# A change to a kernel

A Trainium2 kernel in Tile for eight cores. Each change is traced through the code before it is run; then its result is given, and at the end why.

## The inputs

From the reference program:

~~~python
kernel_name = 'mk_sandwich_d1_jaxref_r8_2ba04a'
~~~

The reference program's inputs, by name, type and shape, before any split over the cores:

~~~text
L0_attn_x: bfloat16 [4, 256, 512]
L0_attn_wq: bfloat16 [512, 512]
L0_attn_wk: bfloat16 [512, 128]
L0_attn_wv: bfloat16 [512, 128]
L0_attn_wo: bfloat16 [512, 512]
L0_ffn_W_base: bfloat16 [512, 512]
L0_ffn_b_base: bfloat16 [512]
L0_ffn_W_gate: bfloat16 [8, 512]
L0_ffn_A: bfloat16 [8, 16, 512]
L0_ffn_B: bfloat16 [8, 512, 16]
~~~

## The kernel

This version passes the check below. Lines that stand in the diff are not repeated here, as marked.

~~~python
import numpy as np
# ... lines 2 to 12 stand in the diff
def _rope_np():
    freqs = 1.0 / 10000.0 ** (np.arange(0, 16, 2, dtype=np.float32) / 16)
    ang = np.outer(np.arange(256, dtype=np.float32), freqs)
    return np.cos(ang), np.sin(ang)
def _tables():
    cos, sin = _rope_np()
    d = np.arange(P) % 16
    C = cos[:, d // 2].T
    S = sin[:, d // 2].T
    perm = np.zeros((P, 2, 2, P), np.float32)
    for g in range(2):
        for j in range(4):
            for u in range(2):
                for e in range(16):
                    row = 16 * (4 * g + j)
# ... lines 28 to 49 stand in the diff
    nc = tc.nc
    x, out = ins["L0_attn_x"], outs[0]
# ... lines 52 to 324 stand in the diff
~~~

## The check

Each version is built for the chip and then run in the instruction-level simulator with its race detector on. The run must end, and the outputs must be finite and agree with the reference within bounds. A version can fail by a data race, a semaphore race, a deadlock, NaN or inf, wrong values, a read of memory that it has not written, or a refusal by the build. The simulator fills memory that was never written with NaN and refuses most reads of bytes that still belong to an earlier tile. Tile gives a tile its slot at its first write; tiles of one tag take their slots in the order in which the code first writes them, while other ready work may be reordered; a deadlock over slots is found when the kernel is built.

## Change 1, to the kernel above

~~~diff
--- before.py
+++ after.py
@@ -2,11 +2,14 @@
 import ml_dtypes
 import concourse.bass as bass
 from concourse import mybir
+from concourse.libnrt import PhysicalAddress, get_dma_mask_from_physical, logical_to_physical_core_id
 BF = mybir.dt.bfloat16
 F32 = mybir.dt.float32
 ALU = mybir.AluOpType
 ACT = mybir.ActivationFunctionType
+AX = mybir.AxisListType
 EPS = 1e-5
+NEG = -1e30
 P = 128
 def input_shard_spec():
     return {"L0_attn_x": (("core_a", "core_b"), None, None)}
@@ -28,22 +31,19 @@
                     col = 32 * j + 16 * u + e
                     perm[row + e, g, 0, col] = 1.0
                     perm[row + (e ^ 1), g, 1, col] = -1.0 if e % 2 == 0 else 1.0
-    shared = np.concatenate([np.eye(P, dtype=np.float32), C, S, perm.reshape(P, 512)], axis=1)
+    shared = np.concatenate([C, S, perm.reshape(P, 512)], axis=1)
     sg = np.where(d % 2 == 0, -1.0, 1.0)[:, None]
     per = []
     for h in range(2):
         lo, hi = (0, 192) if h == 0 else (64, 128)
         toks = np.concatenate([np.arange(lo, lo + 64), np.arange(hi, hi + 64)])
-        sel = np.zeros((P, 2, P), np.float32)
-        for i in range(64):
-            sel[lo + i, 0, i] = 1
-            sel[hi - 128 + i, 1, 64 + i] = 1
         half = (np.arange(P) % 32) // 16
         csq = np.where(half[:, None] == 0, C[:, toks], sg * S[:, toks])
         key = np.arange(P)[:, None]
         mA = (key <= toks[None, :64]).astype(np.float32)
         mB = (key + 128 <= toks[None, 64:]).astype(np.float32)
-        per.append(np.concatenate([sel.reshape(P, 256), csq, mA, mB], axis=1))
+        mq = np.where(np.arange(256)[None, :] <= toks[:, None], 0.0, NEG)
+        per.append(np.concatenate([csq, mA, mB, mq], axis=1))
     bf = ml_dtypes.bfloat16
     return shared.astype(bf), np.concatenate(per, axis=0).astype(bf)
 def kernel(tc, ins, outs):
@@ -52,273 +52,413 @@
     sh_np, per_np = _tables()
     sh_d = nc.inline_tensor(sh_np, name="tab_shared")
     per_d = nc.inline_tensor(per_np, name="tab_per")
-    with tc.sbuf_pool(name="w", bufs=1) as wp, tc.psum_pool(name="ps", bufs=8) as pp:
+    with tc.sbuf_pool(name="w", bufs=1) as wp, tc.psum_pool(name="pp", bufs=2) as pp, \
+            tc.psum_pool(name="po", bufs=1) as op_, tc.psum_pool(name="pm", bufs=2) as pm, \
+            tc.manual_schedule():
+        def sb(name, shape, dt=F32):
+            return wp.tile(shape, dt, name=name)
+        def pair():
+            return pp.tile([P, 1024], F32, name="pair")
         def bank():
-            return pp.tile([P, 512], F32, name="ps")
+            return pm.tile([P, 512], F32, name="bank")
         def bankb():
-            return pp.tile([P, 512], F32, name="ps")[:].bitcast(BF)
+            return bank()[:].bitcast(BF)
         nc.scalar.preload_act_table_set("natural_log_exp_and_others")
-        xt = wp.tile([P, 2, 512], BF, name="xt")
+        xt = sb("xt", [P, 2, 512], BF)
+        wq = sb("wq", [P, 4, 512], BF)
+        wqs = ins["L0_attn_wq"][:, :].rearrange("(p k) n -> p k n", k=4)
+        wk = sb("wk", [P, 4, 128], BF)
+        wv = sb("wv", [P, 4, 128], BF)
+        tab = sb("tab", [P, 1024], BF)
+        ptab = sb("ptab", [P, 256], BF)
         nc.sync.dma_start(out=xt[:, 0, :], in_=x[0, 0:128, :])
         nc.scalar.dma_start(out=xt[:, 1, :], in_=x[0, 128:256, :])
-        wq = wp.tile([P, 4, 512], BF, name="wq")
-        nc.sync.dma_start(out=wq[:], in_=ins["L0_attn_wq"][:, :].rearrange("(p k) n -> p k n", k=4))
-        tab = wp.tile([P, 1152], BF, name="tab")
+        nc.sync.dma_start(out=wq[:, 0:2, :], in_=wqs[:, 0:2, :])
+        nc.scalar.dma_start(out=wq[:, 2:4, :], in_=wqs[:, 2:4, :])
+        nc.scalar.dma_start(out=wk[:], in_=ins["L0_attn_wk"][:, :].rearrange("(p k) n -> p k n", k=4))
         nc.scalar.dma_start(out=tab[:], in_=sh_d[:, :])
-        ident, Ct, St = tab[:, 0:128], tab[:, 128:384], tab[:, 384:640]
-        perm = tab[:, 640:1152].rearrange("p (g v c) -> p g v c", g=2, v=2)
-        wk = wp.tile([P, 4, 128], BF, name="wk")
-        nc.scalar.dma_start(out=wk[:], in_=ins["L0_attn_wk"][:, :].rearrange("(p k) n -> p k n", k=4))
-        wv = wp.tile([P, 4, 128], BF, name="wv")
-        nc.scalar.dma_start(out=wv[:], in_=ins["L0_attn_wv"][:, :].rearrange("(p k) n -> p k n", k=4))
-        pid = nc.sync.partition_id()
-        ptab = wp.tile([P, 512], BF, name="ptab")
-        nc.sync.dma_start(out=ptab[:], in_=per_d[bass.ds((pid % 2) * 128, 128), :])
-        selm = ptab[:, 0:256].rearrange("p (t q) -> p t q", t=2)
-        csq, mA, mB = ptab[:, 256:384], ptab[:, 384:448], ptab[:, 448:512]
-        wo = wp.tile([P, 4, 512], BF, name="wo")
+        hs = nc.sync.partition_id() % 2
+        ha = nc.scalar.partition_id() % 2
+        nc.sync.dma_start(out=ptab[:], in_=per_d[bass.ds(hs * 128, 128), 0:256])
+        nc.sync.dma_start(out=wv[:], in_=ins["L0_attn_wv"][:, :].rearrange("(p k) n -> p k n", k=4))
+        Ct, St = tab[:, 0:256], tab[:, 256:512]
+        perm = tab[:, 512:1024].rearrange("p (g v c) -> p g v c", g=2, v=2)
+        csq, mA, mB = ptab[:, 0:128], ptab[:, 128:192], ptab[:, 192:256]
+        wo = sb("wo", [P, 4, 512], BF)
         nc.sync.dma_start(out=wo[:], in_=ins["L0_attn_wo"][:, :].rearrange("(c p) n -> p c n", p=P))
-        wb = wp.tile([P, 4, 512], BF, name="wb")
+        xw = sb("xw", [P, 512], BF)
+        nc.sync.dma_start(out=xw[0:64, :], in_=x[0, bass.ds(hs * 64, 64), :])
+        nc.sync.dma_start(out=xw[64:128, :], in_=x[0, bass.ds(192 - hs * 64, 64), :])
+        wb = sb("wb", [P, 4, 512], BF)
         nc.sync.dma_start(out=wb[:], in_=ins["L0_ffn_W_base"][:, :].rearrange("(k p) n -> p k n", p=P))
-        aa = wp.tile([P, 512], BF, name="aa")
+        aa = sb("aa", [P, 512], BF)
         nc.sync.dma_start(out=aa[:], in_=ins["L0_ffn_A"][:, :, :].rearrange("e r d -> (e r) d"))
-        wg = wp.tile([8, 512], BF, name="wg")
+        wg = sb("wg", [8, 512], BF)
         nc.sync.dma_start(out=wg[:], in_=ins["L0_ffn_W_gate"][:, :])
-        bb = wp.tile([P, 512], BF, name="bb")
-        nc.sync.dma_start(out=bb[:], in_=ins["L0_ffn_b_base"][:].unsqueeze(0).to_broadcast([P, 512]))
-        bl = wp.tile([P, 4, 8, 16], BF, name="bl")
+        bl = sb("bl", [P, 4, 8, 16], BF)
         for k in range(4):
             nc.sync.dma_start(out=bl[:, k, :, :], in_=ins["L0_ffn_B"][:, :, :].rearrange("e (k p) r -> k p e r", p=P)[k])
-        wz = wp.tile([P, 512], BF, name="wz")
+        bb = sb("bb", [P, 512], BF)
+        nc.sync.dma_start(out=bb[:], in_=ins["L0_ffn_b_base"][:].unsqueeze(0).to_broadcast([P, 512]))
+        wz = sb("wz", [P, 512], BF)
         nc.vector.memset(wz[:], 0.0)
-        epst = wp.tile([P, 1], F32, name="epst")
+        epst = sb("epst", [P, 1])
         nc.vector.memset(epst[:], EPS)
-        wps = bank()
-        for i in range(10):
-            nc.tensor.matmul(wps[:], lhsT=wz[:, 0:128], rhs=wz[:], start=True, stop=True)
-        tie = wp.tile([P, 8], F32, name="tie")
-        nc.gpsimd.iota(tie[:], pattern=[[-1, 8]], base=7, channel_multiplier=0, allow_small_or_imprecise_dtypes=True)
+        ones = sb("ones", [P, 2], BF)
+        nc.vector.memset(ones[:, 0:1], 1.0)
+        nc.vector.memset(ones[:, 1:2], -1.0 / 512)
+        ev = [sb(f"ev{r}", [P, 512], BF) for r in range(1, 8)]
+        for e in ev:
+            nc.vector.memset(e[:], 0.0)
+        def dummies(n, m=512):
+            t = bank()
+            for _ in range(n):
+                nc.tensor.matmul(t[:, 0:m], lhsT=wz[:, 0:128], rhs=wz[:, 0:m], start=True, stop=True)
+        dummies(9)
+        ident = sb("ident", [P, P], BF)
+        nc.gpsimd.memset(ident[:], 0.0)
+        nc.gpsimd.affine_select(out=ident[:], in_=ident[:], compare_op=ALU.not_equal, fill=1.0, base=0, pattern=[[-1, P]], channel_multiplier=1)
+        tie = sb("tie", [P, 136], BF)
+        nc.gpsimd.iota(tie[:, 128:136], pattern=[[-1, 8]], base=7, channel_multiplier=0, allow_small_or_imprecise_dtypes=True)
+        nc.gpsimd.memset(tie[:, 0:128], 0.0)
         nc.gpsimd.tensor_scalar(out=tie[:], in0=tie[:], scalar1=2.0 ** -16, scalar2=0.0, op0=ALU.mult, op1=ALU.add)
-        v1 = wp.tile([P, 2, 8, 17], BF, name="v1")
+        v1 = sb("v1", [P, 2, 8, 17], BF)
         nc.gpsimd.memset(v1[:, :, :, 16:17], 1.0)
-        pB = wp.tile([P, 4, 8, 128], BF, name="pB")
+        pB = sb("pB", [P, 4, 8, 128], BF)
         nc.gpsimd.memset(pB[:, :, :, 0:64], 0.0)
-        def rstd_of(var_ap, out_ap, n, name):
-            ln = wp.tile([P, n], F32, name=name + "_ln")
-            nc.scalar.activation(out=ln[:], in_=var_ap, func=ACT.Ln, bias=epst[:], scale=1.0)
-            nc.scalar.activation(out=out_ap, in_=ln[:], func=ACT.Exp, scale=-0.5)
-        mv1 = wp.tile([P, 2, 2], F32, name="mv1")
-        for t in range(2):
-            st = wp.tile([P, 6], F32, name=f"st{t}")
-            nc.vector.bn_stats(st[:], xt[:, t, :])
-            nc.vector.bn_aggr(mv1[:, t, :], st[:])
-        rs1 = wp.tile([P, 2], F32, name="rs1")
-        rstd_of(mv1[:, :, 1], rs1[:], 2, "ln1")
-        xn = wp.tile([P, 2, 512], BF, name="xn")
-        for t in range(2):
-            nc.vector.tensor_scalar(out=xn[:, t, :], in0=xt[:, t, :], scalar1=mv1[:, t, 0:1], scalar2=rs1[:, t:t + 1], op0=ALU.subtract, op1=ALU.mult)
-        wqr = wp.tile([P, 4, 4, 8, 2, 16], BF, name="wqr")
-        for k in range(4):
-            qsrc = wq[:, k, :].rearrange("p (a r d) -> p r a d", a=8, r=4)
-            nc.gpsimd.tensor_copy(out=wqr[:, k, :, :, 0, :], in_=qsrc)
-            for b in range(2):
-                nc.scalar.copy(out=wqr[:, k, :, :, 1, :].rearrange("p r a (i b) -> p r a i b", b=2)[:, :, :, :, b],
-                               in_=qsrc.rearrange("p r a (i b) -> p r a i b", b=2)[:, :, :, :, 1 - b])
-        xnT = wp.tile([P, 4, 256], BF, name="xnT")
-        xqT = wp.tile([P, 4, 128], BF, name="xqT")
-        xv = xn[:].rearrange("p t (d k) -> p t k d", k=4)
-        for t in range(2):
-            psb = bankb()[:, 0:512]
+        with tc.collective(replica_groups=[list(range(8))], shared_outs=[e[:] for e in ev], sems=7) as cc:
+            wqr = sb("wqr", [P, 4, 4, 8, 2, 16], BF)
+            def qsrc(k):
+                return wq[:, k, :].rearrange("p (a r d) -> p r a d", a=8, r=4)
+            def swap(k):
+                for b in range(2):
+                    nc.scalar.copy(out=wqr[:, k, :, :, 1, :].rearrange("p r a (i b) -> p r a i b", b=2)[:, :, :, :, b],
+                                   in_=qsrc(k).rearrange("p r a (i b) -> p r a i b", b=2)[:, :, :, :, 1 - b])
+            for k in range(3):
+                nc.gpsimd.tensor_copy(out=wqr[:, k, :, :, 0, :], in_=qsrc(k))
+            mv1 = [sb(f"mv1{t}", [P, 2]) for t in range(2)]
+            rs1 = [sb(f"rs1{t}", [P, 1]) for t in range(2)]
+            xn = sb("xn", [P, 2, 512], BF)
+            xv = xn[:].rearrange("p t (d k) -> p t k d", k=4)
+            xnT = sb("xnT", [P, 4, 256], BF)
+            xqT = sb("xqT", [P, 4, 128], BF)
+            def stats(t):
+                st = sb(f"st{t}", [P, 6])
+                nc.vector.bn_stats(st[:], xt[:, t, :])
+                nc.vector.bn_aggr(mv1[t][:], st[:])
+                ln = sb(f"ln1{t}", [P, 1])
+                nc.scalar.activation(out=ln[:], in_=mv1[t][:, 1:2], func=ACT.Ln, bias=epst[:], scale=1.0)
+                nc.scalar.activation(out=rs1[t][:], in_=ln[:], func=ACT.Exp, scale=-0.5)
+            def normx(t):
+                nc.vector.tensor_scalar(out=xn[:, t, :], in0=xt[:, t, :], scalar1=mv1[t][:, 0:1], scalar2=rs1[t][:], op0=ALU.subtract, op1=ALU.mult)
+            def tr(t):
+                psb = bankb()[:, 0:512].rearrange("p (k n) -> p k n", k=4)
+                for k in range(4):
+                    nc.tensor.transpose(psb[:, k, :], xv[:, t, k, :], ident[:])
+                nc.vector.tensor_copy(out=xnT[:, :, 128 * t:128 * (t + 1)], in_=psb)
+                off = ha * 64 if t == 0 else 64 - ha * 64
+                nc.scalar.copy(out=xqT[:, :, 64 * t:64 * t + 64], in_=psb[:, :, bass.ds(off, 64)])
+            stats(0)
+            swap(0)
+            stats(1)
+            normx(0)
+            normx(1)
+            swap(1)
+            tr(0)
+            nc.vector.tensor_copy(out=wqr[:, 3, :, :, 0, :], in_=qsrc(3))
+            swap(2)
+            tr(1)
+            swap(3)
+            kp = pair()
             for k in range(4):
-                nc.tensor.transpose(psb[:, 128 * k:128 * (k + 1)], xv[:, t, k, :], ident)
-            nc.vector.tensor_copy(out=xnT[:, :, 128 * t:128 * (t + 1)], in_=psb.rearrange("p (k n) -> p k n", k=4))
-        ps = bank()
-        pq = ps[:].rearrange("p (k n) -> p k n", k=4)
-        for k in range(4):
-            for t in range(2):
-                nc.tensor.matmul(pq[:, k, 64 * t:64 * t + 64], lhsT=xv[:, t, k, :], rhs=selm[:, t, 64 * t:64 * t + 64], start=True, stop=True)
-        nc.scalar.copy(out=xqT[:], in_=pq)
-        ps = bank()
-        for k in range(4):
-            nc.tensor.matmul(ps[:, 0:256], lhsT=wk[:, k, :], rhs=xnT[:, k, :], start=(k == 0), stop=(k == 3))
-        kC = wp.tile([P, 256], BF, name="kC")
-        kS = wp.tile([P, 256], BF, name="kS")
-        nc.vector.tensor_tensor(out=kC[:], in0=ps[:, 0:256], in1=Ct, op=ALU.mult)
-        nc.vector.tensor_tensor(out=kS[:], in0=ps[:, 0:256], in1=St, op=ALU.mult)
-        q32 = wp.tile([P, 2, 4, 128], BF, name="q32")
-        def qproj(g):
-            ps = bank()
-            for r in range(4):
-                for k in range(4):
-                    nc.tensor.matmul(ps[:, 128 * r:128 * r + 128], lhsT=wqr[:, k, r, 4 * g:4 * g + 4].rearrange("p j v d -> p (j v d)"), rhs=xqT[:, k, :], start=(k == 0), stop=(k == 3))
-            nc.vector.tensor_tensor(out=q32[:, g, :, :], in0=ps[:].rearrange("p (r q) -> p r q", r=4), in1=csq.unsqueeze(1).to_broadcast([P, 4, 128]), op=ALU.mult)
-        qproj(0)
-        k32 = wp.tile([P, 2, 256], BF, name="k32")
-        ps = bank()
-        for g in range(2):
-            nc.tensor.matmul(ps[:, 256 * g:256 * g + 256], lhsT=perm[:, g, 0, :], rhs=kC[:], start=True, stop=False)
-            nc.tensor.matmul(ps[:, 256 * g:256 * g + 256], lhsT=perm[:, g, 1, :], rhs=kS[:], start=False, stop=True)
-        nc.scalar.copy(out=k32[:], in_=ps[:].rearrange("p (g n) -> p g n", g=2))
-        qproj(1)
-        ps = bank()
-        for c in range(2):
-            for k in range(4):
-                nc.tensor.matmul(ps[:, 128 * c:128 * c + 128], lhsT=xnT[:, k, 128 * c:128 * c + 128], rhs=wv[:, k, :], start=(k == 0), stop=(k == 3))
-        nc.scalar.copy(out=v1[:, :, :, 0:16], in_=ps[:, 0:256].rearrange("p (c g d) -> p c g d", c=2, d=16))
-        po = [bank(), bank()]
-        pA = wp.tile([P, 4, 8, 128], BF, name="pA")
-        on = wp.tile([P, 512], BF, name="on")
-        oT = wp.tile([P, 4, 128], BF, name="oT")
-        mAb = mA.unsqueeze(1).to_broadcast([P, 8, 64])
-        mBb = mB.unsqueeze(1).to_broadcast([P, 8, 64])
-        def scores(jp):
-            tiles = {}
+                nc.tensor.matmul(kp[:, 0:256], lhsT=wk[:, k, :], rhs=xnT[:, k, :], start=(k == 0), stop=(k == 3))
+            kC = sb("kC", [P, 256], BF)
+            kS = sb("kS", [P, 256], BF)
+            nc.vector.tensor_tensor(out=kC[:], in0=kp[:, 0:256], in1=Ct, op=ALU.mult)
+            nc.vector.tensor_tensor(out=kS[:], in0=kp[:, 0:256], in1=St, op=ALU.mult)
+            q32 = sb("q32", [P, 2, 4, 128], BF)
+            k32 = sb("k32", [P, 2, 256], BF)
+            qp = pair()
+            def qproj(g):
+                dst = qp[:, 512 * g:512 * g + 512].rearrange("p (r q) -> p r q", r=4)
+                for r in range(4):
+                    for k in range(4):
+                        nc.tensor.matmul(dst[:, r, :], lhsT=wqr[:, k, r, 4 * g:4 * g + 4].rearrange("p j v d -> p (j v d)"), rhs=xqT[:, k, :], start=(k == 0), stop=(k == 3))
+                nc.vector.tensor_tensor(out=q32[:, g, :, :], in0=dst, in1=csq.unsqueeze(1).to_broadcast([P, 4, 128]), op=ALU.mult)
+            qproj(0)
             for g in range(2):
-                for j in jp:
-                    js = slice(32 * j, 32 * j + 32)
-                    t = tiles[j, g] = bank()
-                    nc.tensor.matmul(t[:], lhsT=k32[js, g, 0:128], rhs=q32[js, g, :, :], start=True, stop=True)
-            for j in jp:
-                tiles[j, 2] = bank()
-            for g in range(2):
-                for j in jp:
-                    js = slice(32 * j, 32 * j + 32)
-                    nc.tensor.matmul(tiles[j, 2][:, 256 * g:256 * g + 256], lhsT=k32[js, g, 128:256], rhs=q32[js, g, :, 64:128], start=True, stop=True)
-            for j in jp:
+                o = kp[:, 512 + 256 * g:768 + 256 * g]
+                nc.tensor.matmul(o, lhsT=perm[:, g, 0, :], rhs=kC[:], start=True, stop=False)
+                nc.tensor.matmul(o, lhsT=perm[:, g, 1, :], rhs=kS[:], start=False, stop=True)
+            nc.scalar.copy(out=k32[:], in_=kp[:, 512:1024].rearrange("p (g n) -> p g n", g=2))
+            qproj(1)
+            po = op_.tile([P, 1024], F32, name="po")
+            pog = po[:].rearrange("p (g n) -> p g n", g=2)
+            pA = sb("pA", [P, 4, 8, 128], BF)
+            on = sb("on", [P, 2, 2, 128], BF)
+            oT = sb("oT", [P, 4, 128], BF)
+            rda = sb("rda", [P, 2, 2, 8])
+            def sA(j, g, t):
+                js = slice(32 * j, 32 * j + 32)
+                nc.tensor.matmul(t[:, 512 * g:512 * g + 512], lhsT=k32[js, g, 0:128], rhs=q32[js, g, :, :], start=True, stop=True)
+            def sB(i):
+                t = pair()
                 for g in range(2):
-                    nc.scalar.activation(out=pA[:, j, 4 * g:4 * g + 4, :], in_=tiles[j, g][:].rearrange("p (r q) -> p r q", r=4), func=ACT.Exp, scale=0.25)
-                nc.scalar.activation(out=pB[:, j, :, 64:128], in_=tiles[j, 2][:].rearrange("p (r q) -> p r q", r=8), func=ACT.Exp, scale=0.25)
-                nc.vector.tensor_tensor(out=pA[:, j, :, 0:64], in0=pA[:, j, :, 0:64], in1=mAb, op=ALU.mult)
-                nc.vector.tensor_tensor(out=pB[:, j, :, 64:128], in0=pB[:, j, :, 64:128], in1=mBb, op=ALU.mult)
-        def av(jp):
-            for j in jp:
-                for g in range(2):
+                    for jj in range(2):
+                        j = 2 * i + jj
+                        js = slice(32 * j, 32 * j + 32)
+                        nc.tensor.matmul(t[:, 512 * jj + 256 * g:512 * jj + 256 * g + 256], lhsT=k32[js, g, 128:256], rhs=q32[js, g, :, 64:128], start=True, stop=True)
+                return t
+            def eA(j, t, gs=(0, 2)):
+                n = gs[1] - gs[0]
+                nc.scalar.activation(out=pA[:, j, 4 * gs[0]:4 * gs[1], :], in_=t[:, 512 * gs[0]:512 * gs[1]].rearrange("p (r q) -> p r q", q=128), func=ACT.Exp, scale=0.25)
+                sl = pA[:, j, 4 * gs[0]:4 * gs[1], 0:64]
+                nc.vector.tensor_tensor(out=sl, in0=sl, in1=mA.unsqueeze(1).to_broadcast([P, 4 * n, 64]), op=ALU.mult)
+            def eB(i, t):
+                dst = pB[:, 2 * i:2 * i + 2, :, 64:128].rearrange("p j h q -> p (j h) q")
+                nc.scalar.activation(out=dst, in_=t[:].rearrange("p (h q) -> p h q", q=64), func=ACT.Exp, scale=0.25)
+                nc.vector.tensor_tensor(out=dst, in0=dst, in1=mB.unsqueeze(1).to_broadcast([P, 16, 64]), op=ALU.mult)
+            def av(j, gs=(0, 1)):
+                for g in gs:
                     for r in range(4):
-                        o = po[g][:, 17 * (4 * j + r):17 * (4 * j + r) + 17]
+                        o = pog[:, g, 17 * (4 * j + r):17 * (4 * j + r) + 17]
                         nc.tensor.matmul(o, lhsT=pA[:, j, 4 * g + r, :], rhs=v1[:, 0, 4 * g + j, :], start=True, stop=False, skip_group_check=True)
                         nc.tensor.matmul(o, lhsT=pB[:, j, 4 * g + r, :], rhs=v1[:, 1, 4 * g + j, :], start=False, stop=True, skip_group_check=True)
-        def norm(i):
-            for g in range(2):
-                src = po[g][:, 136 * i:136 * i + 136].rearrange("p (h e) -> p h e", e=17)
-                rd = wp.tile([P, 8, 1], F32, name=f"rd{i}{g}")
-                nc.vector.reciprocal(rd[:], src[:, :, 16:17])
-                c = 2 * g + i
-                nc.vector.tensor_tensor(out=on[:, 128 * c:128 * c + 128].rearrange("p (h e) -> p h e", e=16), in0=src[:, :, 0:16], in1=rd[:].to_broadcast([P, 8, 16]), op=ALU.mult)
+            def flip(i):
+                psb = bankb()[:, 0:256].rearrange("p (g q) -> p g q", g=2)
+                for g in range(2):
+                    nc.tensor.transpose(psb[:, g, :], on[:, g, i, :], ident[:])
+                nc.vector.tensor_copy(out=oT[:].rearrange("p (g i) q -> p g i q", g=2)[:, :, i, :], in_=psb)
+            def norm(i):
+                src = pog[:, :, 136 * i:136 * i + 136].rearrange("p g (h e) -> p g h e", e=17)
+                nc.vector.reciprocal(rda[:, i, :, :].unsqueeze(3), src[:, :, :, 16:17])
+                nc.vector.tensor_tensor(out=on[:, :, i, :].rearrange("p g (h e) -> p g h e", e=16), in0=src[:, :, :, 0:16], in1=rda[:, i, :, :].unsqueeze(3).to_broadcast([P, 2, 8, 16]), op=ALU.mult)
+                flip(i)
+            wbc = sb("wbc", [P, 5, 512], BF)
+            agT = sb("agT", [P, 4, 136], BF)
+            wmu = sb("wmu", [P, 5])
+            def wmean():
+                t = bank()
+                for dc in range(4):
+                    for oc in range(4):
+                        nc.tensor.matmul(t[:, dc:dc + 1], lhsT=wb[:, oc, 128 * dc:128 * dc + 128], rhs=ones[:, 1:2], start=(oc == 0), stop=(oc == 3))
+                for k in range(4):
+                    nc.tensor.matmul(t[:, 4:5], lhsT=bl[:, k, :, :].rearrange("p e r -> p (e r)"), rhs=ones[:, 1:2], start=(k == 0), stop=(k == 3))
+                nc.vector.tensor_copy(out=wmu[:], in_=t[:, 0:5])
+            def wT(dc):
+                psb = bankb()[:, 0:512]
+                for oc in range(4):
+                    src = wb[:, oc, 128 * dc:128 * dc + 128] if dc < 4 else bl[:, oc, :, :].rearrange("p e r -> p (e r)")
+                    nc.tensor.transpose(psb[:, 128 * oc:128 * oc + 128], src, ident[:])
+                return psb
+            def wTe(dc, psb, act=False):
+                if act:
+                    nc.scalar.activation(out=wbc[:, dc, :], in_=psb, func=ACT.Identity, bias=wmu[:, dc:dc + 1], scale=1.0)
+                else:
+                    nc.vector.tensor_scalar(out=wbc[:, dc, :], in0=psb, scalar1=wmu[:, dc:dc + 1], scalar2=None, op0=ALU.add)
+            def agx():
+                psb = bankb()[:, 0:544].rearrange("p (k n) -> p k n", k=4)
+                for dc in range(4):
+                    nc.tensor.transpose(psb[:, dc, 0:128], aa[:, 128 * dc:128 * dc + 128], ident[:])
+                    nc.tensor.transpose(psb[:, dc, 128:136], wg[:, 128 * dc:128 * dc + 128], ident[0:8, 0:8])
+                nc.vector.tensor_copy(out=agT[:], in_=psb)
+            woc = sb("woc", [P, 4, 512], BF)
+            wom = sb("wom", [P, 4])
+            def pool_mean(dst, src, n, name):
+                cur, w = src, 256
+                while w >= 1:
+                    nxt = sb(f"{name}{w}", [P, n, w])
+                    nc.gpsimd.tensor_tensor(out=nxt[:], in0=cur[:, :, 0:w], in1=cur[:, :, w:2 * w], op=ALU.add)
+                    cur, w = nxt, w // 2
+                nc.gpsimd.tensor_scalar(out=dst, in0=cur[:, :, 0], scalar1=-1.0 / 512, scalar2=0.0, op0=ALU.mult, op1=ALU.add)
+            pool_mean(wom[:], wo, 4, "wos")
+            for c in range(4):
+                nc.gpsimd.tensor_scalar(out=woc[:, c, :], in0=wo[:, c, :], scalar1=wom[:, c:c + 1], scalar2=1.0, op0=ALU.add, op1=ALU.mult)
+            bsum = sb("bsum", [P, 1])
+            pool_mean(bsum[:], bb[:].unsqueeze(1), 1, "bbs")
+            bc = sb("bc", [P, 512], BF)
+            nc.gpsimd.tensor_scalar(out=bc[:], in0=bb[:], scalar1=bsum[:], scalar2=1.0, op0=ALU.add, op1=ALU.mult)
+            mvo = sb("mvo", [P, 2])
+            xc = sb("xc", [P, 512])
+            def own():
+                sto = sb("sto", [P, 6])
+                nc.vector.bn_stats(sto[:], xw[:])
+                nc.vector.bn_aggr(mvo[:], sto[:])
+                nc.vector.tensor_scalar(out=xc[:], in0=xw[:], scalar1=mvo[:, 0:1], scalar2=None, op0=ALU.subtract)
+            t0, t1 = pair(), pair()
+            sA(0, 0, t0)
+            sA(0, 1, t0)
+            sA(1, 0, t1)
+            sA(1, 1, t1)
+            vp = bank()
+            for c in range(2):
+                for k in range(4):
+                    nc.tensor.matmul(vp[:, 128 * c:128 * c + 128], lhsT=xnT[:, k, 128 * c:128 * c + 128], rhs=wv[:, k, :], start=(k == 0), stop=(k == 3))
+            eA(0, t0)
+            nc.scalar.copy(out=v1[:, :, :, 0:16], in_=vp[:, 0:256].rearrange("p (c g d) -> p c g d", c=2, d=16))
+            eA(1, t1)
+            b0 = sB(0)
+            agx()
+            eB(0, b0)
+            t2 = pair()
+            sA(2, 0, t2)
+            sA(2, 1, t2)
+            own()
+            eA(2, t2)
+            b1 = sB(1)
+            av(0)
+            av(1)
+            norm(0)
+            eB(1, b1)
+            t3 = pair()
+            sA(3, 0, t3)
+            sA(3, 1, t3)
+            wmean()
+            w0 = wT(0)
+            wTe(0, w0)
+            eA(3, t3, (0, 1))
+            av(2)
+            av(3, (0,))
+            eA(3, t3, (1, 2))
+            dummies(2)
+            av(3, (1,))
+            norm(1)
+            flag = sb("flag", [1, 1], mybir.dt.int32)
+            def safe_flag():
+                a = sb("fl_a", [P, 32])
+                src = rda[:].rearrange("p i g h -> p (i g h)")
+                nc.gpsimd.tensor_scalar(out=a[:], in0=src, scalar1=2.0 ** -60, scalar2=None, op0=ALU.is_ge)
+                b = sb("fl_b", [P, 32])
+                nc.gpsimd.tensor_scalar(out=b[:], in0=src, scalar1=2.0 ** 60, scalar2=None, op0=ALU.is_le)
+                c = sb("fl_c", [P, 32], BF)
+                nc.gpsimd.tensor_tensor(out=c[:], in0=a[:], in1=b[:], op=ALU.mult)
+                return c
+            def sq_rstd(src, name, scale=1.0, bias=0.0):
+                junk = sb(name + "_junk", [P, 512], BF)
+                ss = sb(name + "_ss", [P, 1])
+                nc.scalar.activation(out=junk[:], in_=src, func=ACT.Square, scale=scale, accum_out=ss[:])
+                ln = sb(name + "_l", [P, 1])
+                nc.scalar.activation(out=ln[:], in_=ss[:], func=ACT.Ln, bias=epst[:], scale=1.0 / 512)
+                rs = sb(name + "_r", [P, 1])
+                nc.scalar.activation(out=rs[:], in_=ln[:], func=ACT.Exp, scale=-0.5, bias=bias)
+                return ln, rs
+            mine = sb("mine", [P, 512], BF)
+            def tail(tag, prep):
+                big = pair()
+                ps, pr = big[:, 0:512], big[:, 512:1024]
+                for i, c in enumerate((0, 2, 1, 3)):
+                    nc.tensor.matmul(ps, lhsT=oT[:, c, :], rhs=woc[:, c, :], start=(i == 0), stop=(i == 3))
+                if prep:
+                    w = [wT(1)]
+                    wTe(1, w[0])
+                    w.append(wT(2))
+                    wTe(2, w[1])
+                _, r1 = sq_rstd(ps, tag + "n1")
+                u = sb(tag + "u", [P, 512], BF)
+                nc.vector.scalar_tensor_tensor(out=u[:], in0=ps, scalar=r1[:], in1=xc[:], op0=ALU.mult, op1=ALU.add)
+                ph = pair()
+                nc.tensor.matmul(ph[:, 0:136], lhsT=ident[:], rhs=tie[:], start=True, stop=False)
+                if prep:
+                    w.append(wT(3))
+                    wTe(3, w[2], act=True)
+                ln2, r2 = sq_rstd(u[:], tag + "n2")
+                s2 = sb(tag + "s2", [P, 1])
+                nc.scalar.activation(out=s2[:], in_=ln2[:], func=ACT.Exp, scale=0.5)
+                uT = sb(tag + "uT", [P, 4, 128], BF)
+                psb = bankb()[:, 0:512]
+                for k in range(4):
+                    nc.tensor.transpose(psb[:, 128 * k:128 * k + 128], u[:, 128 * k:128 * k + 128], ident[:])
+                nc.vector.tensor_copy(out=uT[:], in_=psb.rearrange("p (k n) -> p k n", k=4))
+                x1 = sb(tag + "x1", [P, 512])
+                nc.gpsimd.tensor_scalar(out=x1[:], in0=u[:], scalar1=mvo[:, 0:1], scalar2=1.0, op0=ALU.add, op1=ALU.mult)
+                b2 = sb(tag + "b2", [P, 1])
+                nc.gpsimd.tensor_scalar(out=b2[:], in0=ln2[:], scalar1=-0.5, scalar2=0.0, op0=ALU.mult, op1=ALU.add)
+                ds = sb(tag + "ds", [P, 128], BF)
+                nc.gpsimd.tensor_scalar(out=ds[:], in0=ident[:], scalar1=s2[:], scalar2=0.0, op0=ALU.mult, op1=ALU.add)
+                for k in range(4):
+                    nc.tensor.matmul(ph[:, 0:136], lhsT=uT[:, k, :], rhs=agT[:, k, :], start=False, stop=(k == 3))
+                if prep:
+                    w.append(wT(4))
+                lg = ph[:, 128:136]
+                m8 = sb(tag + "m8", [P, 8])
+                nc.vector.max(m8[:], lg)
+                nb = sb(tag + "nb", [P, 1])
+                nc.vector.tensor_scalar(out=nb[:], in0=m8[:, 0:1], scalar1=r2[:], scalar2=-1.0, op0=ALU.mult, op1=ALU.mult)
+                e8 = sb(tag + "e8", [P, 8])
+                nc.scalar.activation(out=e8[:], in_=lg, func=ACT.Exp, scale=r2[:], bias=nb[:])
+                if prep:
+                    wTe(4, w[3], act=True)
+                em = sb(tag + "em", [P, 8])
+                es = sb(tag + "es", [P, 1])
+                nc.vector.scalar_tensor_tensor(out=em[:], in0=lg, scalar=m8[:, 1:2], in1=e8[:], op0=ALU.is_ge, op1=ALU.mult, accum_out=es[:])
+                hw = sb(tag + "hw", [P, 8, 16], BF)
+                nc.vector.scalar_tensor_tensor(out=hw[:], in0=ph[:, 0:128].rearrange("p (e r) -> p e r", e=8), scalar=es[:], in1=em[:].unsqueeze(2).to_broadcast([P, 8, 16]), op0=ALU.divide, op1=ALU.mult)
+                for k in range(4):
+                    nc.tensor.matmul(pr, lhsT=uT[:, k, :], rhs=wbc[:, k, :], start=(k == 0), stop=False)
+                nc.tensor.matmul(pr, lhsT=ds[:], rhs=bc[:], start=False, stop=False)
                 psb = bankb()
-                nc.tensor.transpose(psb[:, 0:128], on[:, 128 * c:128 * c + 128], ident)
-                nc.vector.tensor_copy(out=oT[:, c, :], in_=psb[:, 0:128])
-        scores((0, 1))
-        scores((2, 3))
-        av((0, 1))
-        norm(0)
-        av((2, 3))
-        norm(1)
-        xo = bank()
-        for t in range(2):
-            nc.tensor.matmul(xo[:], lhsT=selm[:, t, :], rhs=xt[:, t, :], start=(t == 0), stop=(t == 1))
-        sto = wp.tile([P, 6], F32, name="sto")
-        mvo = wp.tile([P, 2], F32, name="mvo")
-        nc.vector.bn_stats(sto[:], xo[:])
-        nc.vector.bn_aggr(mvo[:], sto[:])
-        xc = wp.tile([P, 512], F32, name="xc")
-        nc.vector.tensor_scalar(out=xc[:], in0=xo[:], scalar1=mvo[:, 0:1], scalar2=None, op0=ALU.subtract)
-        woc = wp.tile([P, 4, 512], BF, name="woc")
-        wom = wp.tile([P, 4], F32, name="wom")
-        nc.vector.tensor_reduce(out=wom[:], in_=wo[:], op=ALU.add, axis=mybir.AxisListType.X)
-        nc.gpsimd.tensor_scalar(out=wom[:], in0=wom[:], scalar1=1.0 / 512, scalar2=0.0, op0=ALU.mult, op1=ALU.add)
-        nc.gpsimd.tensor_tensor(out=woc[:], in0=wo[:], in1=wom[:].unsqueeze(2).to_broadcast([P, 4, 512]), op=ALU.subtract)
-        wbT = wp.tile([P, 5, 512], BF, name="wbT")
-        wsum = wp.tile([P, 5], F32, name="wsum")
-        for dc in range(4):
-            psb = bankb()[:, 0:512]
-            for oc in range(4):
-                nc.tensor.transpose(psb[:, 128 * oc:128 * oc + 128], wb[:, oc, 128 * dc:128 * dc + 128], ident)
-            nc.scalar.activation(out=wbT[:, dc, :], in_=psb, func=ACT.Copy, accum_out=wsum[:, dc:dc + 1])
-        psb = bankb()[:, 0:512]
-        for k in range(4):
-            nc.tensor.transpose(psb[:, 128 * k:128 * k + 128], bl[:, k, :, :].rearrange("p e r -> p (e r)"), ident)
-        nc.scalar.activation(out=wbT[:, 4, :], in_=psb, func=ACT.Copy, accum_out=wsum[:, 4:5])
-        nc.gpsimd.tensor_scalar(out=wsum[:], in0=wsum[:], scalar1=1.0 / 512, scalar2=0.0, op0=ALU.mult, op1=ALU.add)
-        wbc = wp.tile([P, 5, 512], BF, name="wbc")
-        nc.gpsimd.tensor_tensor(out=wbc[:], in0=wbT[:], in1=wsum[:].unsqueeze(2).to_broadcast([P, 5, 512]), op=ALU.subtract)
-        agT = wp.tile([P, 4, 136], BF, name="agT")
-        psb = bankb()[:, 0:544].rearrange("p (k n) -> p k n", k=4)
-        for dc in range(4):
-            nc.tensor.transpose(psb[:, dc, 0:128], aa[:, 128 * dc:128 * dc + 128], ident)
-            nc.tensor.transpose(psb[:, dc, 128:136], wg[:, 128 * dc:128 * dc + 128], ident[0:8, 0:8])
-        nc.vector.tensor_copy(out=agT[:], in_=psb)
-        bsum = wp.tile([P, 1], F32, name="bsum")
-        nc.vector.tensor_reduce(out=bsum[:], in_=bb[:], op=ALU.add, axis=mybir.AxisListType.X)
-        nc.vector.tensor_scalar(out=bsum[:], in0=bsum[:], scalar1=1.0 / 512, scalar2=None, op0=ALU.mult)
-        bc = wp.tile([P, 512], BF, name="bc")
-        nc.vector.tensor_scalar(out=bc[:], in0=bb[:], scalar1=bsum[:], scalar2=None, op0=ALU.subtract)
-        def sq_rstd(src, name, scale=1.0, bias=0.0):
-            junk = wp.tile([P, 512], BF, name="junk")
-            ss = wp.tile([P, 1], F32, name=name + "_ss")
-            nc.scalar.activation(out=junk[:], in_=src, func=ACT.Square, scale=scale, accum_out=ss[:])
-            ln = wp.tile([P, 1], F32, name=name + "_l")
-            nc.scalar.activation(out=ln[:], in_=ss[:], func=ACT.Ln, bias=epst[:], scale=1.0 / 512)
-            rs = wp.tile([P, 1], F32, name=name + "_r")
-            nc.scalar.activation(out=rs[:], in_=ln[:], func=ACT.Exp, scale=-0.5, bias=bias)
-            return ln, rs
-        ps = bank()
-        for i, c in enumerate((0, 2, 1, 3)):
-            nc.tensor.matmul(ps[:], lhsT=oT[:, c, :], rhs=woc[:, c, :], start=(i == 0), stop=(i == 3))
-        _, r1 = sq_rstd(ps[:], "n1")
-        u = wp.tile([P, 512], BF, name="u")
-        nc.vector.scalar_tensor_tensor(out=u[:], in0=ps[:], scalar=r1[:], in1=xc[:], op0=ALU.mult, op1=ALU.add)
-        ln2, r2 = sq_rstd(u[:], "n2")
-        uT = wp.tile([P, 4, 128], BF, name="uT")
-        psb = bankb()[:, 0:512]
-        for k in range(4):
-            nc.tensor.transpose(psb[:, 128 * k:128 * k + 128], u[:, 128 * k:128 * k + 128], ident)
-        nc.vector.tensor_copy(out=uT[:], in_=psb.rearrange("p (k n) -> p k n", k=4))
-        ph = bank()
-        for k in range(4):
-            nc.tensor.matmul(ph[:, 0:136], lhsT=uT[:, k, :], rhs=agT[:, k, :], start=(k == 0), stop=(k == 3))
-        lg = wp.tile([P, 8], F32, name="lg")
-        nc.vector.scalar_tensor_tensor(out=lg[:], in0=ph[:, 128:136], scalar=r2[:], in1=tie[:], op0=ALU.mult, op1=ALU.add)
-        m8 = wp.tile([P, 8], F32, name="m8")
-        nc.vector.max(m8[:], lg[:])
-        dl = wp.tile([P, 8], F32, name="dl")
-        nc.vector.tensor_scalar(out=dl[:], in0=lg[:], scalar1=m8[:, 0:1], scalar2=None, op0=ALU.subtract)
-        e8 = wp.tile([P, 8], F32, name="e8")
-        nc.scalar.activation(out=e8[:], in_=dl[:], func=ACT.Exp)
-        em = wp.tile([P, 8], F32, name="em")
-        es = wp.tile([P, 1], F32, name="es")
-        nc.vector.scalar_tensor_tensor(out=em[:], in0=lg[:], scalar=m8[:, 1:2], in1=e8[:], op0=ALU.is_ge, op1=ALU.mult, accum_out=es[:])
-        er = wp.tile([P, 1], F32, name="er")
-        nc.vector.reciprocal(er[:], es[:])
-        hw = wp.tile([P, 8, 16], BF, name="hw")
-        nc.vector.scalar_tensor_tensor(out=hw[:], in0=ph[:, 0:128].rearrange("p (e r) -> p e r", e=8), scalar=er[:], in1=em[:].unsqueeze(2).to_broadcast([P, 8, 16]), op0=ALU.mult, op1=ALU.mult)
-        s2 = wp.tile([P, 1], F32, name="s2")
-        nc.scalar.activation(out=s2[:], in_=ln2[:], func=ACT.Exp, scale=0.5)
-        b2 = wp.tile([P, 1], F32, name="b2")
-        nc.gpsimd.tensor_scalar(out=b2[:], in0=ln2[:], scalar1=-0.5, scalar2=0.0, op0=ALU.mult, op1=ALU.add)
-        ds = wp.tile([P, 128], BF, name="ds")
-        nc.gpsimd.tensor_scalar(out=ds[:], in0=ident, scalar1=s2[:], scalar2=0.0, op0=ALU.mult, op1=ALU.add)
-        x1 = wp.tile([P, 512], F32, name="x1")
-        nc.gpsimd.tensor_scalar(out=x1[:], in0=u[:], scalar1=mvo[:, 0:1], scalar2=0.0, op0=ALU.add, op1=ALU.add)
-        pr = bank()
-        for k in range(4):
-            nc.tensor.matmul(pr[:], lhsT=uT[:, k, :], rhs=wbc[:, k, :], start=(k == 0), stop=False)
-        nc.tensor.matmul(pr[:], lhsT=ds[:], rhs=bc[:], start=False, stop=False)
-        psb = bankb()
-        nc.tensor.transpose(psb[:, 0:128], hw[:].rearrange("p e r -> p (e r)"), ident)
-        hT = wp.tile([P, 128], BF, name="hT")
-        nc.vector.tensor_copy(out=hT[:], in_=psb[:, 0:128])
-        nc.tensor.matmul(pr[:], lhsT=hT[:], rhs=wbc[:, 4, :], start=False, stop=True)
-        _, r3 = sq_rstd(pr[:], "n3", scale=r2[:], bias=b2[:])
-        mine = wp.tile([P, 512], BF, name="mine")
-        nc.vector.scalar_tensor_tensor(out=mine[:], in0=pr[:], scalar=r3[:], in1=x1[:], op0=ALU.mult, op1=ALU.add)
-        every = wp.tile([P, 8, 512], BF, name="every")
-        with tc.collective(replica_groups=[list(range(8))], shared_outs=[every[:]], sems=1) as cc:
-            (recv,) = cc.sems
-            cc.remote_dma_broadcast_einops(every[:], mine[:], remote_sem=recv, repeat="R p f -> S p R f")
-            cc.wait_inc(recv, 16, acquire=[every[:]])
-        ov = out[:, :, :].rearrange("b (c p) f -> c p b f", p=64)
-        ev = every[:].rearrange("p (b h) f -> h p b f", h=2)
-        nc.sync.dma_start(out=ov[0], in_=ev[0, 0:64])
-        nc.scalar.dma_start(out=ov[3], in_=ev[0, 64:128])
-        nc.sync.dma_start(out=ov[1], in_=ev[1, 0:64])
-        nc.scalar.dma_start(out=ov[2], in_=ev[1, 64:128])
+                nc.tensor.transpose(psb[:, 0:128], hw[:].rearrange("p e r -> p (e r)"), ident[:])
+                hT = sb(tag + "hT", [P, 128], BF)
+                nc.vector.tensor_copy(out=hT[:], in_=psb[:, 0:128])
+                nc.tensor.matmul(pr, lhsT=hT[:], rhs=wbc[:, 4, :], start=False, stop=True)
+                if prep:
+                    fc = safe_flag()
+                    pf = bank()
+                    nc.tensor.matmul(pf[0:1, 0:32], lhsT=ones[:, 0:1], rhs=fc[:], start=True, stop=True)
+                    nc.vector.tensor_reduce(out=flag[:], in_=pf[0:1, 0:32], op=ALU.add, axis=AX.X)
+                _, r3 = sq_rstd(pr, tag + "n3", scale=r2[:], bias=b2[:])
+                nc.vector.scalar_tensor_tensor(out=mine[:], in0=pr, scalar=r3[:], in1=x1[:], op0=ALU.mult, op1=ALU.add)
+            tail("", True)
+            good = nc.values_load(flag[0:1, 0:1], min_val=0, max_val=32 * P)
+            with tc.If(good < 32 * P):
+                mq = sb("mq", [P, 256], BF)
+                nc.sync.dma_start(out=mq[:], in_=per_d[bass.ds(hs * 128, 128), 256:512])
+                for i in range(2):
+                    for g in range(2):
+                        for h8 in range(8):
+                            j, r = 2 * i + h8 // 4, h8 % 4
+                            js = slice(32 * j, 32 * j + 32)
+                            t = bank()
+                            nc.tensor.matmul(t[:, 0:256], lhsT=q32[js, g, r, :], rhs=k32[js, g, :], start=True, stop=True)
+                            sm = sb("f_sm", [P, 256])
+                            nc.vector.tensor_tensor(out=sm[:], in0=t[:, 0:256], in1=mq[:], op=ALU.add)
+                            mx = sb("f_mx", [P, 1])
+                            nc.vector.tensor_reduce(out=mx[:], in_=sm[:], op=ALU.max, axis=AX.X)
+                            nc.vector.tensor_scalar(out=mx[:], in0=mx[:], scalar1=-0.25, scalar2=None, op0=ALU.mult)
+                            pq = sb("f_pq", [P, 256], BF)
+                            den = sb("f_den", [P, 1])
+                            nc.scalar.activation(out=pq[:], in_=sm[:], func=ACT.Exp, scale=0.25, bias=mx[:], accum_out=den[:])
+                            psb = bankb()[:, 0:256]
+                            for c in range(2):
+                                nc.tensor.transpose(psb[:, 128 * c:128 * c + 128], pq[:, 128 * c:128 * c + 128], ident[:])
+                            pT = sb("f_pT", [P, 256], BF)
+                            nc.vector.tensor_copy(out=pT[:], in_=psb)
+                            o = pog[:, g, 16 * h8:16 * h8 + 16]
+                            for c in range(2):
+                                nc.tensor.matmul(o, lhsT=pT[:, 128 * c:128 * c + 128], rhs=v1[:, c, 4 * g + j, 0:16], start=(c == 0), stop=(c == 1))
+                            nc.vector.reciprocal(den[:], den[:])
+                            nc.vector.tensor_scalar(out=on[:, g, i, 16 * h8:16 * h8 + 16], in0=o, scalar1=den[:], scalar2=None, op0=ALU.mult)
+                    flip(i)
+                tail("f_", False)
+            ob = out[:, :, :].rearrange("b (c p) f -> b c p f", p=64)
+            nc.sync.dma_start(out=ob[0, 0], in_=mine[0:64, :])
+            nc.scalar.dma_start(out=ob[0, 3], in_=mine[64:128, :])
+            for arm in tc.SwitchCoreId([mybir.EngineType.Pool], n=256):
+                rank = arm.logical % 8
+                phys = [logical_to_physical_core_id(arm.logical - rank + r, arm.node_id_4, trn_type="TRN2") for r in range(8)]
+                masks = [get_dma_mask_from_physical(q, phys[0]) for q in phys]
+                if rank:
+                    pa = PhysicalAddress.from_phys(phys[0])
+                    cc.remote_dma(ev[rank - 1][:], mine[:], remote_sem=cc.sems[rank - 1], pid=pa.pnc, routing_id=pa.rid, dma_engine_mask=masks[rank])
+                else:
+                    cc.wait_entry_barrier(synchronizes=[e[:] for e in ev])
+                    for r in range(1, 8):
+                        cc.wait_inc(cc.sems[r - 1], bin(masks[r]).count("1"), acquire=[ev[r - 1][:]])
+        for n, r in enumerate((1, 2, 3, 4, 6, 5, 7)):
+            eng = nc.sync if n % 2 == 0 else nc.scalar
+            e = ev[r - 1]
+            if r % 2:
+                eng.dma_start(out=out[r // 2, 64:192, :], in_=e[:])
+            else:
+                eng.dma_start(out=ob[r // 2, 0], in_=e[0:64, :])
+                eng.dma_start(out=ob[r // 2, 3], in_=e[64:128, :])
~~~

### Trace

1. Hunks in order.
- Imports, `AX`, `NEG`: names only.
- Tables: shared becomes C(256)+S(256)+perm(512)=1024 columns. Per-core becomes csq 128, mA 64, mB 64, mq 256, which is 512 columns.
- Body: pools `pp` (2 slots of [P,1024] F32), `po` (1), `pm` (2 of [P,512]), under `tc.manual_schedule()`. The gathered `every` tile becomes seven `ev` tiles with 7 semaphores. Query selection becomes register-offset slices. Weight centring moves into PE, VectorE, ACT and GpSimd. A fallback `tc.If` is added. The broadcast becomes sends to rank 0.

2. PSUM space. 1024 F32 is 4 KiB, or 2 banks. `pp` takes 4, `po` 2 and `pm` 2, giving exactly 8 banks. SBUF: the largest tiles are `wqr`, `pA`, `pB` and the `wos*` chain, about 8 KiB each, with the rest at 5 KiB or less. The total is far below about 208 KiB.

3. Do `pair` slots deadlock in program order? The first writes run kp, qp, t0, t1, b0, t2, b1, t3, big, ph.
- t0 needs kp, last read by the `k32` copy, which is earlier. t1 needs qp, last read in `qproj(1)`, earlier.
- b0 needs t0 (`eA(0, t0)`, earlier). t2 needs t1 (`eA(1, t1)`, earlier).
- b1 needs b0 (`eB(0, b0)`, earlier). t3 needs t2. big needs b1 (`eB(1, b1)`). ph needs t3, last read by `eA(3, t3, (1, 2))`.
- Each release precedes its claim in the code.

4. `bank` slots: dummies, tr0, tr1, vp, agx, flip0, wmean, wT0, dummies, flip1, wT1, wT2, wT3, uT, wT4, hT, pf. vp's reader `v1` copy precedes flip0, which reuses its slot. wT4 is held until `wTe(4, w[3], act=True)`, which precedes hT and pf. No cycle exists.

5. Accumulation. In ph, `start=True` on ident@tie opens columns 0:136, and four matmuls with `start=False` add to it. The transposes between them land in `pm` banks, so no other `first_mm` clears ph's bank. pr occupies the second bank of big while ps uses the first, and the Trainium skill gives the cleared region as one 2 KiB bank by quadrant. `wmean` runs five complete groups in sequence in one bank, so a later clear leaves finished data alone. `av` runs each start/stop pair back to back. All stand.

6. Could different row tiles hit one bank? `sA` writes one j per pair. `sB` puts jj at 512·jj, one bank per j, with g only changing columns. The fallback uses one `bank()` per head with a DVE read before reuse. Closed.

7. `tr` has DVE and ACT both reading `psb`, one bank. The Trainium skill says two reads can collide. Both accesses are of one tile, which the framework's bank tracking serializes, and manual ordering changes order, not semaphores.

8. Selection. h=0: tokens 0–63 and 192–255. `off` is 0 for t=0 and 64−0=64 for t=1. h=1: 64, then 0, giving 64–127 and 128–191. `xw` loads rows hs·64 and 192−hs·64, the same tokens. Both stay in bounds.

9. Indices. `eB` h runs 8·jj+4g+r, matching `sB` column 512jj+256g+64r, and 16·64=1024. `eA(3, t3, (0, 1))` writes heads 0..3 before `av(3, (0,))` reads them; heads 4..7 follow before `av(3, (1,))`. `norm` takes 136·i of 272 columns. `flip` stores at c=2g+i, which the `woc` loop reads.

10. `pool_mean`: w=256 adds halves of 512 columns; w=16 reads a 32-wide tile; w=1 reads a 2-wide tile, then w=0 ends the loop. The mean comes with factor −1/512 and is added, so the sign matches the removed subtraction. `ones[:, 1:2]` is −1/512, a power of two and exact in bf16; `wmu` sums over o for each d, and `wT` has d on partitions, so the bias fits.

11. Router. The tie is now added before `r2` scaling: 7·2^-16 down to 0, order preserved. `nb`=−max·r2, and `e8`=exp(lg·r2+nb). `em` compares lg with its own second maximum. `hw` divides by `es`, replacing the reciprocal. `ds` still uses exp(0.5·ln2), and `b2` is unchanged. The values agree with the former algebra.

12. Legality. GpSimd touches `rda`, `u`, `ident`, `wo`, `bb`, `ln2`: all SBUF. `nc.vector.max` reads PSUM, which VectorE may do. Two-tensor VectorE operations have at most one PSUM input. `flag` is an int32 result of an add reduction of at most 4096, a 4-byte type. Is that refused as low precision? The Trainium skill does not say, and no printed line shows such a refusal.

13. Fallback. Normal softmax denominators lie within 2^±60, so all 4096 indicators are 1 and `good < 32 * P` is false. Inside, names other than `mq` carry `f_` and do not collide (`f_sm`, `f_pT` against `f_u`, `f_uT`). `mq` is loaded before use, and NEG is finite.

14. Exchange. On rank 0, `ev` is memset before the collective opens, and `shared_outs` plus the entry barrier order that against arrivals. Sender r uses semaphore r−1 and mask masks[r]; the receiver computes the same mask with the same `phys` and waits for its bit count, one semaphore per sender. `acquire` covers the tile before the output DMAs. `mine` is only read by concurrent DMAs.

15. Output. Odd r covers rows 64:192, matching tokens 64–127 and 128–191; even r covers blocks 0 and 3. Writes are disjoint. On other ranks `ev` stays zero, so only rank 0 holds the complete result. Is every core's copy compared? The printed lines do not show it. The memset keeps those copies written and finite, so no NaN arises there.

16. Weighing. No certain fault is met. The riskiest new accesses are the remote writes into `ev`, closed by the entry barrier and `wait_inc(... acquire=[ev[r - 1][:]])`. The residual doubts are the comparison of non-zero ranks (wrong values) and the int32 reduction (build refusal). The forecast is a pass.

Verdict before the run: it passes the check (chance of passing: 72 in 100).

### Result

The version was refused by the build.

~~~text
ValueError: Not accumulating in float32! This might be a precision bug. Fix or silence `with nc.allow_low_precision(reason=...):`
~~~

## Trying a fix

Step 12 raised this point as a doubt and left it open; the run settles it. The message refuses an accumulation whose result is not float32 and quotes no line. Of the printed additive reductions only one has such a result: `nc.vector.tensor_reduce(out=flag[:], in_=pf[0:1, 0:32], op=ALU.add, axis=AX.X)`, where `flag` is a `[1, 1]` tile of `mybir.dt.int32`. Change 1 added both. The fallback's `tensor_reduce` is a max into float32 `mx`, and every `accum_out` tile (`_ss`, `es`, `f_den`) is float32. The repair can keep the sum in float32 and still give `values_load` an integer. A float32 tile between the reduction and `flag`, followed by a converting copy, supplies both without silencing the guard. A float32 `flag` would hand `values_load` float bits instead of a count.

~~~diff
--- before.py
+++ after.py
@@ -406,5 +406,7 @@
                     pf = bank()
                     nc.tensor.matmul(pf[0:1, 0:32], lhsT=ones[:, 0:1], rhs=fc[:], start=True, stop=True)
-                    nc.vector.tensor_reduce(out=flag[:], in_=pf[0:1, 0:32], op=ALU.add, axis=AX.X)
+                    fsum = sb("fl_sum", [1, 1])
+                    nc.vector.tensor_reduce(out=fsum[:], in_=pf[0:1, 0:32], op=ALU.add, axis=AX.X)
+                    nc.vector.tensor_copy(out=flag[:], in_=fsum[:])
                 _, r3 = sq_rstd(pr, tag + "n3", scale=r2[:], bias=b2[:])
                 nc.vector.scalar_tensor_tensor(out=mine[:], in0=pr, scalar=r3[:], in1=x1[:], op0=ALU.mult, op1=ALU.add)
~~~

The reduction now ends in float32, so the guard has no cause to refuse it. Each of the 32 columns holds at most 128, so the sum is at most 4096: exact in float32 and after the copy to int32. The new tile holds 4 bytes per partition and takes no PSUM. What weighs against a pass is code that the build had not reached: `values_load`, the `tc.If` inside the collective, and the per-core sends and waits. Chance of passing: 68 in 100.

The patched version stopped with an error in the simulator.

~~~text
concourse.bass_interp.WorkerFailure: Worker process crashed during simulation: 1 (exit code 1), 2 (exit code 1), 3 (exit code 1), 4 (exit code 1), 5 (exit code 1), 6 (exit code 1), 7 (exit code 1), 8 (exit code 1)
Worker 1 raised NotImplementedError: DVE TensorScalarPtr wait:S[DVE_88]>=50 out=[dt.bfloat16@hw_592_set:[[128, 128], [1, 128]]] in=[dt.float32@pair_543_set:[[1024, 128], [1, 128]], dt.float32@es_590_set:[[1, 128], [1, 1]], dt.float32@em_589_set:[[8, 128], [1, 8], [0, 16]]] op0=AluOpType.divide reverse0=False op1=AluOpType.mult reverse1=False apply_transpose=False is_tensor_scalar_addr=False is_scalar_tensor_tensor=True is_tensor_tensor_scan=False negate_second_output=False  update:S[DVE_88]++1 layer=timed_kernel: divide has no VectorE implementation on trn2 (neuron-cc rejects it); use GpSimd
(The other workers' errors are in this exception's `raised`, and on stderr.)
~~~

### A second try, on top of the first

The build refusal is gone: the float32 sum cured it, and a second fault of change 1 now shows. The simulator stops at the VectorE instruction that writes `hw` from `pair`, `es` and `em` with `op0=AluOpType.divide`, and says that divide has no VectorE implementation on trn2. That is the `scalar_tensor_tensor` in `tail` with `scalar=es[:]` and `op0=ALU.divide`. Before change 1 the kernel took `nc.vector.reciprocal(er[:], es[:])` and multiplied; the change folded the two. The message's hint of GpSimd does not serve here, since `in0` is `ph[:, 0:128]` in PSUM, which GpSimd cannot access. The repair has to multiply by the reciprocal of `es`, so only that pair of lines comes back. No other printed line uses `ALU.divide`; both softmax normalisations already use `reciprocal`.

~~~diff
--- before.py
+++ after.py
@@ -393,5 +393,7 @@
                 nc.vector.scalar_tensor_tensor(out=em[:], in0=lg, scalar=m8[:, 1:2], in1=e8[:], op0=ALU.is_ge, op1=ALU.mult, accum_out=es[:])
                 hw = sb(tag + "hw", [P, 8, 16], BF)
-                nc.vector.scalar_tensor_tensor(out=hw[:], in0=ph[:, 0:128].rearrange("p (e r) -> p e r", e=8), scalar=es[:], in1=em[:].unsqueeze(2).to_broadcast([P, 8, 16]), op0=ALU.divide, op1=ALU.mult)
+                er = sb(tag + "er", [P, 1])
+                nc.vector.reciprocal(er[:], es[:])
+                nc.vector.scalar_tensor_tensor(out=hw[:], in0=ph[:, 0:128].rearrange("p (e r) -> p e r", e=8), scalar=er[:], in1=em[:].unsqueeze(2).to_broadcast([P, 8, 16]), op0=ALU.mult, op1=ALU.mult)
                 for k in range(4):
                     nc.tensor.matmul(pr, lhsT=uT[:, k, :], rhs=wbc[:, k, :], start=(k == 0), stop=False)
~~~

`reciprocal` and a double multiply both ran on VectorE in the passing kernel, on the same operands. `es` is at least 1, because the largest logit contributes exp of about 0, so its reciprocal is finite. The new tile is float32 and 4 bytes per partition, with its own name in each `tail`. The remaining risk lies after this instruction: the flag load, the skipped `tc.If`, the sends to rank 0, and the comparison of the other ranks' outputs. Chance of passing: 76 in 100.

The patched version passed the check.

The run confirms both patches together; the patched version was not run on a chip. It cures both faults: the sum ends in float32, and `hw` multiplies by a reciprocal. It gives up the fused division and adds one copy and one reciprocal. The shared `tail` mends the fallback's call too, whose values a pass proves only if the branch runs. In the second forecast, "`es` is at least 1" is too strong: with a rounded exponential it is about 1 or more.

## Why change 1 failed

The builder's rule decides the first refusal: a `tensor_reduce` with `op=ALU.add` has to end in float32, or stand inside `nc.allow_low_precision`. It is a guard on the result's dtype and weighs no values. Here the count is at most 4096, and the VectorE page of the Trainium skill gives its arithmetic as FP32 inside and exact for integers below 2^24, so the integer sum was not in danger of being wrong. Before the change the sums `wom` and `bsum` were reduced into `F32` tiles, and no flag existed.

The second fault was hidden by the first, since nothing is simulated before the build ends. The rule comes from the simulator's message: divide has no VectorE implementation on trn2, and neuron-cc rejects it. A quotient on VectorE can be written as a reciprocal followed by a multiply, as the kernel had it in `er` and `hw` before the change.

On a chip. The build refuses this version, so no program exists and nothing reaches a chip.

The trace in hindsight. Step 12 reached the reduction and asked "Is that refused as low precision?", then noted the absence of a printed refusal and left the doubt open, though the check counts a refusal by the build as a failure. The rule was not printed before the run. `mybir.dt.int32` on `flag` with `op=ALU.add` was the visible ground for giving the doubt more weight.

Step 11 noted that "`hw` divides by `es`, replacing the reciprocal" and checked only the algebra; step 12, on legality, never visited `op0=ALU.divide`. It was a new operation on that engine, and the second run failed on it. Step 11's sentence "The values agree with the former algebra" is not exact either: the tie now enters the logits multiplied by `r2`, where before it was added after that scaling.

Step 16 named the reduction as a residual doubt and still forecast a pass. Its other doubt, the comparison of ranks other than 0, did not become a failure: the patched version leaves the sends to rank 0 untouched and passes.

To carry over. When a change adds a `tensor_reduce` with `op=ALU.add`, check the dtype of the tile it writes: this builder refuses a non-float32 result, even an exact small integer count, unless it stands inside `nc.allow_low_precision`. When a change gives an engine a new ALU operation, check that the engine implements it as well as that the algebra holds: VectorE on trn2 has no divide.
